# A change to a kernel

A Trainium2 kernel in Tile for eight cores. Each change is traced through the code before it is run; then its result is given, and at the end why.

## The inputs

From the reference program:

~~~python
kernel_name = 'mk_decoder_postln_d1_seqx_r8_18f8ac'
~~~

The reference program's inputs, by name, type and shape, before any split over the cores:

~~~text
x: bfloat16 [4, 256, 256]
ctx_1024: bfloat16 [4, 256, 128]
L0_attn_wq: bfloat16 [256, 256]
L0_attn_wk: bfloat16 [256, 256]
L0_attn_wv: bfloat16 [256, 256]
L0_attn_wo: bfloat16 [256, 256]
L0_attn_rel_pos: bfloat16 [127, 8]
L0_xattn_in_proj_w: bfloat16 [256, 128]
L0_xattn_conv_w: bfloat16 [256, 1, 4]
L0_xattn_conv_b: bfloat16 [256]
L0_xattn_x_proj_w: bfloat16 [40, 256]
L0_xattn_dt_proj_w: bfloat16 [256, 8]
L0_xattn_dt_proj_b: bfloat16 [256]
L0_xattn_A_log: bfloat16 [256, 16]
L0_xattn_D: bfloat16 [256]
L0_ffn_Wr: bfloat16 [256, 4]
L0_ffn_br: bfloat16 [4]
L0_ffn_Wg: bfloat16 [4, 256, 1024]
L0_ffn_Wu: bfloat16 [4, 256, 1024]
L0_ffn_Wd: bfloat16 [4, 1024, 256]
~~~

## The kernel

This version passes the check below.

~~~python
from contextlib import ExitStack
import concourse.bass as bass
import concourse.tile as tile
from concourse import mybir
from concourse.libnrt import get_dma_mask_from_physical
from concourse.replica_groups import get_cc_xor_peer_info
from concourse.libnrt import PhysicalAddress, logical_to_physical_core_id
F32 = mybir.dt.float32
BF = mybir.dt.bfloat16
F16 = mybir.dt.float16
U32 = mybir.dt.uint32
ACT = mybir.ActivationFunctionType
OP = mybir.AluOpType
AX = mybir.AxisListType
GROUP = [list(range(8))]
BATCH = ("core_a", "core_b")
RT8 = 8.0 ** 0.5
def input_shard_spec():
    return {
        "x": (BATCH, None, None),
        "ctx_1024": (BATCH, None, None),
        "L0_xattn_dt_proj_w": ("hbm", None),
        "L0_xattn_dt_proj_b": ("hbm",),
        "L0_xattn_A_log": ("hbm", None),
        "L0_xattn_D": ("hbm",),
    }
def bcast(ap, dim, n):
    a = [list(p) for p in ap.ap]
    a.insert(dim, [0, n])
    return bass.AP(ap.tensor, ap.offset, a)
def peer_of(arm):
    info = get_cc_xor_peer_info(arm.logical, 1, node_id_4=arm.node_id_4)
    return info.peer_pid, info.peer_routing_id, info.peer_dma_mask
def rank0_of(arm):
    src = logical_to_physical_core_id(arm.logical, arm.node_id_4)
    dst = logical_to_physical_core_id(arm.logical - arm.logical % 8, arm.node_id_4)
    pa = PhysicalAddress.from_phys(dst, node_id=arm.node_id_4)
    return pa.pnc, pa.rid, get_dma_mask_from_physical(src, dst)
def kernel(tc: tile.TileContext, ins: dict, outs: list) -> None:
    nc = tc.nc
    v, s, g, pe, sy = nc.vector, nc.scalar, nc.gpsimd, nc.tensor, nc.sync
    out = outs[0]
    I = {k.replace("L0_", ""): a for k, a in ins.items()}
    with (
        tc.tile_pool(name="cst", bufs=1) as P,
        tc.tile_pool(name="psS", bufs=4, space=bass.MemoryType.PSUM) as PS,
        tc.tile_pool(name="psM", bufs=3, space=bass.MemoryType.PSUM) as PM,
        tc.tile_pool(name="psY", bufs=1, space=bass.MemoryType.PSUM) as PY,
        tc.tile_pool(name="dr", bufs=1, space=bass.MemoryType.DRAM) as DR,
        ExitStack() as es,
    ):
        with tc.manual_schedule():
            ctxn = P.tile([128, 2, 128], BF, name="ctxn")
            ipn = P.tile([128, 2, 128], BF, name="ipn")
            xn = P.tile([128, 2, 256], BF, name="xn")
            cw = P.tile([128, 2, 4], BF, name="cw")
            cb = P.tile([128, 2, 1], BF, name="cb")
            xpn = P.tile([40, 2, 128], BF, name="xpn")
            relr = P.tile([127, 8], BF, name="relr")
            wn = {w: P.tile([128, 2, 256], BF, name="n" + w) for w in ("wq", "wk", "wv", "wo")}
            def load_w(eng, w):
                eng.dma_start(wn[w][:], I["attn_" + w][:, :].rearrange("(c p) i -> p c i", p=128))
            sy.dma_start(ctxn[:], I["ctx_1024"][0].rearrange("(c p) d -> p c d", p=128))
            s.dma_start(ipn[:], I["xattn_in_proj_w"][:, :].rearrange("(c p) d -> p c d", p=128))
            sy.dma_start(xn[:], I["x"][0].rearrange("(c p) d -> p c d", p=128))
            s.dma_start(cw[:], I["xattn_conv_w"][:, 0, :].rearrange("(c p) j -> p c j", p=128))
            load_w(sy, "wk")
            s.dma_start(cb[:], I["xattn_conv_b"][:].rearrange("(c p) -> p c", p=128).unsqueeze(2))
            load_w(sy, "wq")
            sy.dma_start(relr[:], I["attn_rel_pos"][:, :])
            sy.dma_start(xpn[:], I["xattn_x_proj_w"][:, :].rearrange("r (c p) -> r c p", p=128))
            load_w(sy, "wo")
            pid = sy.partition_id()
            own = sy.snap((pid % 2) * 128, min_val=0, max_val=128)
            oth = sy.snap(128 - own, min_val=0, max_val=128)
            wg = P.tile([128, 4, 2, 1024], BF, name="wg")
            wu = P.tile([128, 4, 2, 1024], BF, name="wu")
            wd = P.tile([128, 4, 8, 256], BF, name="wd")
            def load_e(e, which):
                for k_, t_, nm_ in (("g", wg, "ffn_Wg"), ("u", wu, "ffn_Wu")):
                    if k_ in which:
                        for c, ro in ((0, own), (1, oth)):
                            sy.dma_start(t_[:, e, c], I[nm_][e][bass.ds(ro, 128), :])
                if "d" in which:
                    sy.dma_start(wd[:, e], I["ffn_Wd"][e].rearrange("(c p) d -> p c d", p=128))
            ident = P.tile([128, 128], BF, name="ident")
            anti = P.tile([128, 128], BF, name="anti")
            clip = P.tile([128, 512], BF, name="clip")
            identf = P.tile([128, 128], F32, name="identf")
            warm = P.tile([128, 512], BF, name="warm")
            v.memset(ident[:], 0.0)
            v.memset(warm[:], 0.0)
            v.memset(anti[:], 0.0)
            v.memset(clip[:], 0.0)
            g.affine_select(out=ident[:], in_=ident[:], compare_op=OP.not_equal, fill=1.0, base=0,
                            pattern=[[-1, 128]], channel_multiplier=1)
            dtn = P.tile([128, 8], BF, name="dtn")
            g.dma_start(dtn[:], I["xattn_dt_proj_w"][:, :])
            par = P.tile([128, 2], BF, name="par")
            g.dma_start(par[:, 0:1], I["xattn_dt_proj_b"][:].unsqueeze(1))
            alog = P.tile([128, 16], BF, name="alog")
            g.dma_start(alog[:], I["xattn_A_log"][:, :])
            g.dma_start(par[:, 1:2], I["xattn_D"][:].unsqueeze(1))
            load_w(g, "wv")
            wr = P.tile([128, 2, 4], BF, name="wr")
            brr = P.tile([1, 4], BF, name="brr")
            g.dma_start(wr[:], I["ffn_Wr"][:, :].rearrange("(c p) e -> p c e", p=128))
            g.dma_start(brr[:], I["ffn_br"][:].unsqueeze(0))
            g.affine_select(out=clip[:], in_=clip[:], compare_op=OP.not_equal, fill=1.0, base=-192,
                            pattern=[[1, 512]], channel_multiplier=-1)
            g.affine_select(out=clip[:, 0:256], in_=clip[:, 0:256], compare_op=OP.is_gt, fill=1.0, base=-192,
                            pattern=[[1, 256]], channel_multiplier=1000)
            g.affine_select(out=clip[:, 256:512], in_=clip[:, 256:512], compare_op=OP.is_gt, fill=1.0, base=126062,
                            pattern=[[-1, 256]], channel_multiplier=-1000)
            g.affine_select(out=anti[:], in_=anti[:], compare_op=OP.not_equal, fill=1.0, base=-127,
                            pattern=[[1, 128]], channel_multiplier=1)
            gp = g.partition_id()
            gh = g.snap(gp % 2, min_val=0, max_val=1)
            go = g.snap(1 - gh, min_val=0, max_val=1)
            gown = g.snap(gh * 128, min_val=0, max_val=128)
            goth = g.snap(128 - gown, min_val=0, max_val=128)
            gr0 = g.snap(gh * 384, min_val=0, max_val=384)
            gr1 = g.snap(gh * 128 + 128, min_val=0, max_val=256)
            qsgn = P.tile([128, 1], F32, name="qsgn")
            ksgn = P.tile([128, 1], F32, name="ksgn")
            kone = P.tile([128, 1], F32, name="kone")
            ones = P.tile([1, 256], BF, name="ones")
            mhalf = P.tile([128, 1], F32, name="mhalf")
            iota4 = P.tile([128, 4], F32, name="iota4")
            Tq = P.tile([128, 2, 32, 4, 8], BF, name="Tq")
            Tk = P.tile([128, 2, 32, 4, 8], BF, name="Tk")
            VA = P.tile([128, 2, 32, 17], BF, name="VA")
            Mp = P.tile([128, 8, 4, 32], BF, name="Mp")
            lg = P.tile([128, 8], F32, name="lg")
            rx = P.tile([128, 128], F32, name="rx")
            every = P.tile([128, 8, 256], BF, name="every")
            v.memset(ones[:], 1.0)
            v.memset(mhalf[:], -0.5)
            for e in range(4):
                v.memset(iota4[:, e:e + 1], float(e))
            v.memset(lg[:], -3.0e38)
            v.memset(Tk[:, :, :, 3, :], 0.0)
            v.memset(Tq[:, :, :, 3, :], 0.0)
            v.memset(VA[:, :, :, 16:17], 1.0)
            v.memset(Mp[:], 0.0)
            dAb = [P.tile([128, 2, 256], F32, name="dA%d" % i) for i in range(5)]
            for t in dAb:
                v.memset(t[:, :, 0:1], 0.0)
            vp = v.partition_id()
            vown = v.snap((vp % 2) * 128, min_val=0, max_val=128)
            voth = v.snap(128 - vown, min_val=0, max_val=128)
            def heat(n, pool=PM, tag="m"):
                pw_ = pool.tile([128, 512], F32, name="pheat", tag=tag)
                for _ in range(n):
                    pe.matmul(pw_[:], lhsT=warm[:, 0:128], rhs=warm[:], start=True, stop=True)
            heat(5)
            v.tensor_copy(identf[:], ident[:])
            i4 = identf[:].rearrange("p (a r d) -> p a r d", a=4, r=4)
            v.tensor_reduce(out=qsgn[:], in_=i4[:, :, 1, :], axis=AX.XY, op=OP.add, negate=True)
            v.tensor_reduce(out=ksgn[:], in_=i4[:, :, 2, :], axis=AX.XY, op=OP.add, negate=True)
            v.tensor_reduce(out=kone[:], in_=i4[:, :, 3, 0:1], axis=AX.XY, op=OP.add)
            v.tensor_tensor(out=ksgn[:], in0=ksgn[:], in1=kone[:], op=OP.add)
            one1 = P.tile([1, 2], F32, name="one1")
            s.activation(one1[:, 0:1], mhalf[0:1], ACT.Tanh)
            pt = PM.tile([128, 4, 128], BF, name="pt", tag="m")
            for c in range(2):
                pe.transpose(pt[:, c], ctxn[:, c], ident[:])
            for c in range(2):
                pe.transpose(pt[:, 2 + c], ipn[:, c], ident[:])
            ctxT = P.tile([128, 4, 128], BF, name="ctxT")
            v.tensor_copy(ctxT[:], pt[:])
            xps = PM.tile([128, 2, 256], F32, name="xps", tag="m")
            for c in range(2):
                pe.matmul(xps[:, c], lhsT=ctxT[:, 2 + c], rhs=ctxT[:, 0:2].rearrange("p c l -> p (c l)"), start=True, stop=True)
            cwf = P.tile([128, 2, 5], F32, name="cwf")
            v.tensor_copy(cwf[:, :, 0:4], cw[:])
            v.tensor_copy(cwf[:, :, 4:5], cb[:])
            parf = P.tile([128, 2], F32, name="parf")
            g.tensor_scalar(out=parf[:, 0:1], in0=par[:, 0:1], scalar1=1.0, scalar2=1.0, op0=OP.mult, op1=OP.mult)
            g.tensor_scalar(out=parf[:, 1:2], in0=par[:, 1:2], scalar1=0.5, scalar2=1.0, op0=OP.mult, op1=OP.mult)
            px = PM.tile([128, 2, 2, 128], BF, name="px", tag="m")
            for c in range(2):
                for o in range(2):
                    pe.transpose(px[:, c, o], xn[:, o, c * 128:(c + 1) * 128], ident[:])
            xT = P.tile([128, 2, 2, 128], BF, name="xT")
            s.activation(xT[:], px[:], ACT.Copy)
            xTo = P.tile([128, 2, 128], BF, name="xTo")
            g.tensor_copy(xTo[:], xT[:, :, bass.ds(gh, 1), :].rearrange("p c a t -> p c (a t)"))
            xres = P.tile([128, 2, 128], BF, name="xres")
            xnf = xn[:].rearrange("p o d -> p (o d)")
            g.tensor_copy(xres[:, 0], xnf[:, bass.ds(gr0, 128)])
            g.tensor_copy(xres[:, 1], xnf[:, bass.ds(gr1, 128)])
            wrf = P.tile([128, 2, 4], F32, name="wrf")
            g.tensor_copy(wrf[:, 0], wr[:, bass.ds(gh, 1), :].rearrange("p a e -> p (a e)"))
            g.tensor_copy(wrf[:, 1], wr[:, bass.ds(go, 1), :].rearrange("p a e -> p (a e)"))
            g.memset(every[:], 0.0)
            cc = es.enter_context(tc.collective(replica_groups=GROUP, shared_outs=[rx[:], every[:]], sems=2))
            wT = {}
            def wtrans(w, eng, pool=PM, tag="m", mid=None):
                pw = pool.tile([128, 2, 256], BF, name="pw", tag=tag)
                for c in range(2):
                    for o in range(2):
                        pe.transpose(pw[:, c, o * 128:(o + 1) * 128], wn[w][:, o, c * 128:(c + 1) * 128], ident[:])
                if w in ("wq", "wk"):
                    t = Tq if w == "wq" else Tk
                    for c in range(2):
                        s.activation(t[:, c, :, 0:3, :], bcast(pw[:, c].rearrange("p (h d) -> p h d", d=8), 2, 3), ACT.Copy)
                        if mid is not None and c == 0:
                            mid()
                    wT[w] = t[:].rearrange("p c h r d -> p c (h r d)")
                elif eng is None:
                    hold["w", w] = pw
                else:
                    t = P.tile([128, 2, 256], BF, name="T" + w)
                    if eng is s:
                        s.activation(t[:], pw[:], ACT.Copy)
                    else:
                        eng.tensor_copy(t[:], pw[:])
                    wT[w] = t[:]
            QT = P.tile([128, 8, 128], BF, name="QT")
            KT = P.tile([128, 8, 256], BF, name="KT")
            QTn = P.tile([128, 8, 128], BF, name="QTn")
            hold = {}
            def qproj(half, pool, tag):
                pq = pool.tile([128, 4, 128], F32, name="pq", tag=tag)
                for i in range(4):
                    t = half * 4 + i
                    for c in range(2):
                        pe.matmul(pq[:, i], lhsT=wT["wq"][:, c, t * 128:(t + 1) * 128], rhs=xTo[:, c], start=c == 0, stop=c == 1)
                hold["q", half] = pq
            def qhigh(half):
                pq = hold["q", half]
                qh = P.tile([128, 4, 128], BF, name="qh", tag="qh", bufs=2)
                s.activation(qh[:], pq[:], ACT.Copy)
                hold["q", half] = (qh, pq)
            def qlow(half):
                qh, pq = hold["q", half]
                sl = slice(half * 4, half * 4 + 4)
                v.scalar_tensor_tensor(out=QT[:, sl], in0=qh[:], scalar=qsgn[:], in1=pq[:], op0=OP.mult, op1=OP.add)
                g.tensor_scalar(out=QTn[:, sl], in0=QT[:, sl], scalar1=-1.0, scalar2=1.0, op0=OP.mult, op1=OP.mult)
            def kproj(i2, pool, tag):
                pk = pool.tile([128, 2, 256], F32, name="pk", tag=tag)
                for i in range(2):
                    t = i2 * 2 + i
                    for c in range(2):
                        pe.matmul(pk[:, i], lhsT=wT["wk"][:, c, t * 128:(t + 1) * 128], rhs=xT[:, c].rearrange("p o t -> p (o t)"), start=c == 0, stop=c == 1)
                hold["k", i2] = pk
            def khigh(i2):
                pk = hold["k", i2]
                kh = P.tile([128, 2, 256], BF, name="kh", tag="kh", bufs=4)
                s.activation(kh[:], pk[:], ACT.Identity, bias=kone[:])
                hold["k", i2] = (kh, pk)
            def klow(i2):
                kh, pk = hold["k", i2]
                v.scalar_tensor_tensor(out=KT[:, i2 * 2:i2 * 2 + 2], in0=kh[:], scalar=ksgn[:], in1=pk[:], op0=OP.mult, op1=OP.add)
            xc = P.tile([128, 2, 256], F32, name="xc")
            th = P.tile([128, 2, 256], F32, name="th", tag="th")
            u = P.tile([128, 2, 256], F32, name="u")
            def conv(c):
                v.tensor_scalar(out=xc[:, c], in0=xps[:, c], scalar1=cwf[:, c, 3:4], scalar2=cwf[:, c, 4:5], op0=OP.mult, op1=OP.add)
                for j in range(1, 4):
                    v.scalar_tensor_tensor(out=xc[:, c, j:], in0=xps[:, c, :256 - j], scalar=cwf[:, c, 3 - j:4 - j],
                                           in1=xc[:, c, j:], op0=OP.mult, op1=OP.add)
            def ctanh(c):
                s.activation(th[:, c], xc[:, c], ACT.Tanh, scale=0.5)
            def silu2(c):
                v.scalar_tensor_tensor(out=u[:, c], in0=th[:, c], scalar=1.0, in1=xc[:, c], op0=OP.add, op1=OP.mult)
            wtrans("wk", s)
            rsum = P.tile([127, 1], F32, name="rsum")
            rsc = P.tile([127, 1], F32, name="rsc")
            rhl = P.tile([127, 2], BF, name="rhl")
            ehl = P.tile([2, 512], BF, name="ehl")
            def relbias():
                pe_ = PS.tile([2, 512], F32, name="pe_", tag="s")
                pe.matmul(pe_[:], lhsT=rhl[:], rhs=clip[0:127, :], start=True, stop=True)
                s.activation(ehl[:], pe_[:], ACT.Copy)
            conv(0)
            v.tensor_reduce(out=rsum[:], in_=relr[:], axis=AX.X, op=OP.add)
            v.tensor_scalar(out=rsc[:], in0=rsum[:], scalar1=RT8 / 8.0, scalar2=None, op0=OP.mult)
            v.tensor_copy(rhl[:, 0:1], rsc[:])
            v.tensor_tensor(out=rhl[:, 1:2], in0=rsc[:], in1=rhl[:, 0:1], op=OP.subtract)
            conv(1)
            heat(3, PS, "s")
            wtrans("wq", s, mid=relbias)
            kproj(0, PS, "s")
            wtrans("wv", None, PS, "s")
            wvT = P.tile([128, 2, 256], BF, name="Twv")
            v.tensor_copy(wvT[:], hold["w", "wv"][:])
            wT["wv"] = wvT[:]
            pxp = PM.tile([128, 2, 40], BF, name="pxp", tag="m")
            for c in range(2):
                pe.transpose(pxp[:, c], xpn[:, c], ident[0:40, 0:40])
            pdt = PY.tile([8, 128], BF, name="pdt", tag="y")
            pe.transpose(pdt[:], dtn[:], ident[:])
            heat(2, PS, "s")
            xpT = P.tile([128, 2, 40], F32, name="xpT")
            dtT = P.tile([8, 128], F32, name="dtT")
            khigh(0)
            ctanh(0)
            s.activation(xpT[:], pxp[:], ACT.Copy, scale=0.5)
            ctanh(1)
            s.activation(dtT[:], pdt[:], ACT.Copy)
            A = P.tile([128, 16], F32, name="A")
            s.activation(A[:], alog[:], ACT.Exp)
            An = P.tile([128, 16], F32, name="An")
            g.tensor_scalar(out=An[:], in0=A[:], scalar1=-1.0, scalar2=1.0, op0=OP.mult, op1=OP.mult)
            qproj(0, PS, "s")
            kproj(1, PM, "m")
            s.activation(one1[:, 1:2], mhalf[0:1], ACT.Softplus)
            qhigh(0)
            khigh(1)
            silu2(0)
            silu2(1)
            klow(0)
            pxd = PY.tile([40, 256], F32, name="pxd", tag="y")
            for c in range(2):
                pe.matmul(pxd[:], lhsT=xpT[:, c], rhs=u[:, c], start=c == 0, stop=c == 1)
            xds = P.tile([40, 256], F32, name="xds")
            v.tensor_copy(xds[:], pxd[:])
            uo = P.tile([128, 256], F32, name="uo")
            g.tensor_copy(uo[:], u[:, bass.ds(gh, 1), :].rearrange("p a l -> p (a l)"))
            kproj(2, PM, "m")
            qproj(1, PM, "m")
            pdl = PY.tile([128, 256], F32, name="pdl", tag="y")
            pe.matmul(pdl[:], lhsT=dtT[:], rhs=xds[0:8, :], start=True, stop=True)
            dt = P.tile([128, 256], F32, name="dt")
            s.activation(dt[:], pdl[:], ACT.Softplus, bias=parf[:, 0:1])
            khigh(2)
            qhigh(1)
            qlow(0)
            klow(1)
            dtu = P.tile([128, 256], F32, name="dtu")
            v.scalar_tensor_tensor(out=dtu[:], in0=dt[:], scalar=0.5, in1=uo[:], op0=OP.mult, op1=OP.mult)
            klow(2)
            qlow(1)
            load_e(0, "g")
            load_e(0, "u")
            ebuf = DR.tile([2, 512], BF, name="ebuf")
            sy.dma_start(ebuf[:, :], ehl[:])
            bias = P.tile([128, 2, 256], BF, name="bias")
            eb = ebuf[:, :]
            sy.dma_start(bias[:], bass.AP(eb.tensor, eb.offset + oth, [[1, 128], [512, 2], [1, 256]]))
            bcd = DR.tile([32, 256], F32, name="bcd")
            sy.dma_start(bcd[:, :], xds[8:40, :])
            Bt, Ct = {}, {}
            bd = bcd[:, :]
            def load_bc(n2, which):
                if which == "B":
                    t = Bt[n2] = P.tile([128, 2, 256], F32, name="Bt", tag="Bt", bufs=5)
                else:
                    t = Ct[n2] = P.tile([128, 2, 256], F32, name="Ct", tag="Ct", bufs=4)
                sy.dma_start(t[:], bass.AP(bd.tensor, bd.offset + ((which == "C") * 16 + n2 * 2) * 256, [[0, 128], [256, 2], [1, 256]]))
            for n2 in range(6):
                load_bc(n2, "B")
                load_bc(n2, "C")
            load_bc(6, "B")
            load_bc(7, "B")
            load_e(0, "d")
            load_e(1, "gud")
            load_bc(6, "C")
            load_bc(7, "C")
            for e in range(2, 4):
                load_e(e, "gud")
            mb = {}
            def m_dA(n2):
                dA = dAb[n2 % 5]
                for i in range(2):
                    n = n2 * 2 + i
                    s.activation(dA[:, i, 1:256], dt[:, 1:256], ACT.Exp, scale=An[:, n:n + 1])
                mb["dA", n2] = dA
            def m_dBu(n2):
                dBu = P.tile([128, 2, 256], F32, name="dBu", tag="dBu", bufs=3)
                g.tensor_tensor(out=dBu[:], in0=bcast(dtu[:], 1, 2), in1=Bt[n2][:], op=OP.mult)
                mb["dBu", n2] = dBu
            def m_scan(n2):
                H = P.tile([128, 2, 256], F32, name="H", tag="H", bufs=2)
                v.tensor_tensor_scan(out=H[:].rearrange("p n l -> p (n l)"), data0=mb["dA", n2][:].rearrange("p n l -> p (n l)"),
                                     data1=mb["dBu", n2][:].rearrange("p n l -> p (n l)"), initial=0.0, op0=OP.mult, op1=OP.add)
                mb["H", n2] = H
            def m_C(n2, eng):
                HC = P.tile([128, 2, 256], F32, name="HC", tag="HC", bufs=3)
                eng.tensor_tensor(out=HC[:], in0=mb["H", n2][:], in1=Ct[n2][:], op=OP.mult)
                mb["HC", n2] = HC
            def m_y(n2):
                if n2 == 0:
                    mb["y"] = PY.tile([128, 256], F32, name="py", tag="y")
                py = mb["y"]
                for i in range(2):
                    n = n2 * 2 + i
                    pe.matmul(py[:], lhsT=identf[:], rhs=mb["HC", n2][:, i], start=n == 0, stop=n == 15)
            S1 = P.tile([128, 8, 4, 256], BF, name="S1")
            banks1 = []
            def p1bias(j):
                ps = PS.tile([128, 2, 256], F32, name="ps", tag="s")
                banks1.append(ps)
                for hl in range(2):
                    pe.matmul(ps[:], lhsT=anti[:], rhs=bcast(bias[:, hl], 1, 2), start=hl == 0, stop=hl == 1)
            def pass1(t2, pair):
                js = (2 * pair, 2 * pair + 1)
                for i in range(2):
                    t = t2 * 2 + i
                    for old in ((True, False) if t2 else (False,)):
                        for j in js:
                            rows = slice(32 * j, 32 * j + 32)
                            pe.matmul(banks1[j][:, i], lhsT=QTn[rows, t - 2] if old else QT[rows, t], rhs=KT[rows, t - 2 * old],
                                      start=False, stop=True, skip_group_check=True)
                for j in js:
                    s.activation(S1[:, t2 * 2:t2 * 2 + 2, j], banks1[j][:], ACT.Copy)
            def maxtree(t0, t1, js=4):
                sl = slice(t0, t1)
                for w in (128, 64, 32, 16):
                    v.tensor_tensor(out=S1[:, sl, 0:js, 0:w], in0=S1[:, sl, 0:js, 0:w], in1=S1[:, sl, 0:js, w:2 * w], op=OP.max)
                v.tensor_reduce(out=Mp[:, sl, 0:js, 24], in_=S1[:, sl, 0:js, 0:16], axis=AX.X, op=OP.max, negate=True)
            QM = P.tile([128, 8, 128], BF, name="QM")
            QMn = P.tile([128, 4, 128], BF, name="QMn")
            def addmax(half):
                pm = PM.tile([128, 4, 128], F32, name="pm", tag="m")
                for i in range(4):
                    t = half * 4 + i
                    pe.matmul(pm[:, i], lhsT=Mp[:, t].rearrange("p a b -> p (a b)"), rhs=ident[:], start=True, stop=True)
                sl = slice(half * 4, half * 4 + 4)
                v.tensor_tensor(out=QM[:, sl], in0=QT[:, sl], in1=pm[:], op=OP.add)
                if half == 0:
                    v.tensor_scalar(out=QMn[:], in0=QM[:, sl], scalar1=-1.0, scalar2=None, op0=OP.mult)
            PT = P.tile([128, 2, 2, 4, 4, 128], F16, name="PT")
            banks2 = {}
            def p2bias(kc, j, pool, tag):
                ps = pool.tile([128, 4, 128], F32, name="ps2", tag=tag)
                banks2[kc, j] = ps
                for hl in range(2):
                    pe.matmul(ps[:], lhsT=bias[:, hl, kc * 128:(kc + 1) * 128], rhs=bcast(anti[:], 1, 4), start=hl == 0, stop=hl == 1)
            def p2scores(kc, th2, pair):
                ks = slice(kc * 128, kc * 128 + 128)
                js = (2 * pair, 2 * pair + 1)
                for i in range(4):
                    t = th2 * 4 + i
                    for old in ((True, False) if th2 else (False,)):
                        for j in js:
                            rows = slice(32 * j, 32 * j + 32)
                            pe.matmul(banks2[kc, j][:, i], lhsT=KT[rows, t - 4 * old, ks], rhs=QMn[rows, i] if old else QM[rows, t],
                                      start=False, stop=True, skip_group_check=True)
                for j in js:
                    s.activation(PT[:, th2, kc, j], banks2[kc, j][:], ACT.Exp, scale=1.0 / RT8)
            ctxs_ = P.tile([128, 2, 256], F32, name="ctxs", tag="th")
            ctxs = ctxs_[:].rearrange("p a (l h d) -> p a l h d", l=2, h=16)
            rec = P.tile([128, 32], F32, name="rec")
            cT = P.tile([128, 2, 2, 128], BF, name="cT")
            pvt = {}
            def pv_mm(th2):
                pctx = (PS if th2 else PM).tile([128, 16, 17], F32, name="pctx", tag="s" if th2 else "m")
                for j in range(4):
                    for i in range(4):
                        h = i * 4 + j
                        for kc in range(2):
                            pe.matmul(pctx[:, h], lhsT=PT[:, th2, kc, j, i], rhs=VA[:, kc, th2 * 16 + h], start=kc == 0, stop=kc == 1)
                pvt[th2] = pctx
            def pv_norm(th2):
                pctx = pvt[th2]
                hs = slice(th2 * 16, th2 * 16 + 16)
                v.reciprocal(rec[:, hs], pctx[:, :, 16])
                v.tensor_tensor(out=ctxs[:, th2].rearrange("p l h d -> p h l d"), in0=pctx[:, :, 0:16].rearrange("p h (l d) -> p h l d", d=8),
                                in1=bcast(bcast(rec[:, hs], 2, 2), 3, 8), op=OP.mult)
            def pv_T(th2):
                pct = PS.tile([128, 128], F32, name="pct", tag="s")
                for hl in range(2):
                    pe.matmul(pct[:], lhsT=ctxs[:, th2, hl].rearrange("p h d -> p (h d)"), rhs=identf[:], start=hl == 0, stop=hl == 1)
                s.activation(cT[:, 0, th2], pct[:], ACT.Copy)
                v.tensor_tensor(out=cT[:, 1, th2], in0=pct[:], in1=cT[:, 0, th2], op=OP.subtract)
            def vproj():
                for o in range(2):
                    pv = PM.tile([128, 256], F32, name="pv", tag="m")
                    for c in range(2):
                        pe.matmul(pv[:], lhsT=xT[:, c, o], rhs=wT["wv"][:, c], start=c == 0, stop=c == 1)
                    pvh = pv[:].rearrange("p (h d) -> p h d", d=8)
                    v.tensor_copy(VA[:, o, :, 0:8], pvh)
                    v.tensor_tensor(out=VA[:, o, :, 8:16], in0=pvh, in1=VA[:, o, :, 0:8], op=OP.subtract)
            m_dBu(0)
            m_dBu(1)
            m_dBu(2)
            for j in range(4):
                p1bias(j)
            for pair in range(2):
                pass1(0, pair)
            vproj()
            wtrans("wo", v)
            woT = P.tile([128, 2, 256], BF, name="woT")
            kproj(3, PM, "m")
            khigh(3)
            klow(3)
            m_dA(0)
            m_dA(1)
            maxtree(0, 2)
            m_scan(0)
            m_C(0, g)
            heat(2, PY, "y")
            for pair in range(2):
                pass1(1, pair)
                heat(1, PY, "y")
            p2bias(0, 0, PM, "m")
            p2bias(0, 1, PM, "m")
            m_scan(1)
            m_C(1, g)
            maxtree(2, 4)
            for pair in range(2):
                pass1(2, pair)
                heat(1, PY, "y")
            pass1(3, 0)
            heat(1, PY, "y")
            addmax(0)
            pass1(3, 1)
            m_dBu(3)
            m_dBu(4)
            g.tensor_copy(woT[:, :, 0:128], wT["wo"][:, :, bass.ds(gown, 128)])
            g.tensor_copy(woT[:, :, 128:256], wT["wo"][:, :, bass.ds(goth, 128)])
            maxtree(4, 6)
            maxtree(6, 8)
            p2bias(0, 2, PS, "s")
            p2scores(0, 0, 0)
            p2bias(0, 3, PS, "s")
            p2scores(0, 0, 1)
            m_dA(2)
            m_scan(2)
            m_C(2, g)
            m_dBu(5)
            m_dA(3)
            m_dA(4)
            p2bias(1, 0, PS, "s")
            p2bias(1, 1, PS, "s")
            addmax(1)
            m_y(0)
            p2scores(0, 1, 0)
            p2scores(0, 1, 1)
            p2scores(1, 0, 0)
            p2bias(1, 2, PM, "m")
            p2bias(1, 3, PM, "m")
            p2scores(1, 0, 1)
            m_dA(5)
            m_y(1)
            m_scan(3)
            m_C(3, v)
            m_dBu(6)
            m_scan(4)
            m_dBu(7)
            m_C(4, g)
            m_y(2)
            m_scan(5)
            m_C(5, v)
            m_dA(6)
            m_y(3)
            m_dA(7)
            p2scores(1, 1, 0)
            pv_mm(0)
            m_scan(6)
            m_C(6, g)
            m_y(4)
            p2scores(1, 1, 1)
            pv_norm(0)
            m_scan(7)
            m_C(7, v)
            m_y(5)
            pv_T(0)
            pv_mm(1)
            heat(2)
            pv_norm(1)
            m_y(6)
            pv_T(1)
            pz = PS.tile([128, 256], F32, name="pz", tag="s")
            pe.matmul(pz[:], lhsT=ident[:], rhs=xres[:].rearrange("p a b -> p (a b)"), start=True, stop=False)
            for c in range(2):
                for hl in range(2):
                    pe.matmul(pz[:], lhsT=cT[:, hl, c], rhs=woT[:, c], start=False, stop=c == 1 and hl == 1)
            m_y(7)
            def layernorm(src, dst, nm, dst2=None):
                st = P.tile([128, 6], F32, name="st" + nm)
                v.bn_stats(st[:], src)
                mv = P.tile([128, 2], F32, name="mv" + nm)
                v.bn_aggr(mv[:], st[:])
                rs = P.tile([128, 1], F32, name="rs" + nm)
                ve = P.tile([128, 1], F32, name="ve" + nm)
                v.tensor_scalar(out=ve[:], in0=mv[:, 1:2], scalar1=1e-5, scalar2=None, op0=OP.add)
                g.tensor_tensor(out=rs[:], in0=ve[:], in1=mhalf[:], op=OP.pow)
                v.tensor_scalar(out=dst, in0=src, scalar1=mv[:, 0:1], scalar2=rs[:], op0=OP.subtract, op1=OP.mult)
                if dst2 is not None:
                    v.tensor_scalar(out=dst2, in0=src, scalar1=mv[:, 0:1], scalar2=rs[:], op0=OP.subtract, op1=OP.mult)
            x1 = P.tile([128, 256], F32, name="x1")
            layernorm(pz[:], x1[:], "1")
            heat(10)
            tg = P.tile([128, 256], F32, name="tg", tag="e1")
            s.activation(tg[:], x1[:], ACT.Tanh, scale=0.5)
            yDn = P.tile([128, 256], F32, name="yDn", tag="e3")
            v.scalar_tensor_tensor(out=yDn[:], in0=uo[:], scalar=parf[:, 1:2], in1=mb["y"][:], op0=OP.mult, op1=OP.add)
            gx = P.tile([128, 256], F32, name="gx", tag="e2")
            for k_, col in ((0, vown), (1, voth)):
                hs_ = slice(k_ * 128, k_ * 128 + 128)
                v.scalar_tensor_tensor(out=gx[:, hs_], in0=yDn[:, bass.ds(col, 128)], scalar=0.5, in1=x1[:, hs_], op0=OP.mult, op1=OP.mult)
            r = P.tile([128, 256], F32, name="r")
            v.scalar_tensor_tensor(out=r[:, 128:256], in0=tg[:, 128:256], scalar=1.0, in1=gx[:, 128:256], op0=OP.add, op1=OP.mult)
            for arm in tc.SwitchCoreId([mybir.EngineType.Pool], n=128):
                p_, rid, mask = peer_of(arm)
                cc.remote_dma(rx[:], r[:, 128:256], remote_sem=cc.sems[0], pid=p_, routing_id=rid, dma_engine_mask=mask)
                cc.wait_inc(cc.sems[0], bin(mask).count("1"), acquire=[rx[:]])
            v.scalar_tensor_tensor(out=r[:, 0:128], in0=tg[:, 0:128], scalar=1.0, in1=gx[:, 0:128], op0=OP.add, op1=OP.mult)
            pr = PM.tile([128, 2, 128], F32, name="pr", tag="m")
            pe.matmul(pr[:, 0], lhsT=r[:, 0:128], rhs=identf[:], start=True, stop=True)
            heat(2)
            pe.matmul(pr[:, 1], lhsT=rx[:], rhs=identf[:], start=True, stop=True)
            z2 = P.tile([128, 256], F32, name="z2")
            v.tensor_tensor(out=z2[:], in0=x1[:], in1=pr[:].rearrange("p a b -> p (a b)"), op=OP.add)
            heat(8)
            x2 = P.tile([128, 256], F32, name="x2")
            x2b = P.tile([128, 256], BF, name="x2b")
            layernorm(z2[:], x2b[:], "2", x2[:])
            px2 = PM.tile([128, 2, 128], BF, name="px2", tag="m")
            for c in range(2):
                pe.transpose(px2[:, c], x2b[:, c * 128:(c + 1) * 128], ident[:])
            x2T = P.tile([128, 2, 128], BF, name="x2T")
            s.activation(x2T[:, 0], px2[:, 0], ACT.Copy)
            v.tensor_copy(x2T[:, 1], px2[:, 1])
            x2n = P.tile([128, 256], F32, name="x2n")
            g.tensor_copy(x2n[:, bass.ds(gown, 128)], x2[:, 0:128])
            g.tensor_copy(x2n[:, bass.ds(goth, 128)], x2[:, 128:256])
            x2f = P.tile([128, 2, 128], F32, name="x2f")
            def router_t():
                px3 = PM.tile([128, 2, 128], F32, name="px3", tag="m")
                for c in range(2):
                    pe.matmul(px3[:, c], lhsT=x2[:, c * 128:(c + 1) * 128], rhs=identf[:], start=True, stop=True)
                v.tensor_copy(x2f[:], px3[:])
            ot = P.tile([128, 4], F32, name="ot")
            def router():
                pl = PM.tile([128, 4], F32, name="pl", tag="m")
                for c in range(2):
                    pe.matmul(pl[:], lhsT=x2f[:, c], rhs=wrf[:, c], start=c == 0, stop=False)
                pe.matmul(pl[:], lhsT=ones[:, 0:128], rhs=brr[:], start=False, stop=True)
                v.tensor_copy(lg[:, 0:4], pl[:])
                mx = P.tile([128, 8], F32, name="mx")
                v.max(mx[:], lg[:])
                ix = P.tile([128, 8], U32, name="ix")
                v.max_index(ix[:], mx[:], lg[:])
                dl = P.tile([128, 4], F32, name="dl")
                v.tensor_scalar(out=dl[:], in0=lg[:, 0:4], scalar1=mx[:, 0:1], scalar2=None, op0=OP.subtract)
                tl = P.tile([128, 4], F32, name="tl")
                s.activation(tl[:], dl[:], ACT.Tanh, scale=0.5)
                ixf = P.tile([128, 1], F32, name="ixf")
                v.tensor_copy(ixf[:], ix[:, 0:1])
                oneh = P.tile([128, 4], F32, name="oneh")
                v.tensor_scalar(out=oneh[:], in0=iota4[:], scalar1=ixf[:], scalar2=None, op0=OP.is_equal)
                hold["r"] = (tl, oneh)
            def router_w():
                tl, oneh = hold["r"]
                dn = P.tile([128, 4], F32, name="dn")
                v.tensor_scalar(out=dn[:], in0=tl[:], scalar1=-1.0, scalar2=1.0, op0=OP.mult, op1=OP.add)
                rd = P.tile([128, 4], F32, name="rd")
                v.reciprocal(rd[:], dn[:])
                el = P.tile([128, 4], F32, name="el")
                v.scalar_tensor_tensor(out=el[:], in0=tl[:], scalar=1.0, in1=rd[:], op0=OP.add, op1=OP.mult)
                den = P.tile([128, 1], F32, name="den")
                v.tensor_reduce(out=den[:], in_=el[:], axis=AX.X, op=OP.add)
                topw = P.tile([128, 1], F32, name="topw")
                v.reciprocal(topw[:], den[:])
                v.tensor_scalar(out=ot[:], in0=oneh[:], scalar1=topw[:], scalar2=None, op0=OP.mult)
            z3 = P.tile([128, 256], F32, name="z3", tag="e2")
            hid, yb = {}, {}
            def gate_up(e, f0, nf):
                pg = PS.tile([128, nf, 128], F32, name="pg", tag="s")
                pu = PS.tile([128, nf, 128], F32, name="pu", tag="s")
                for w_, p_ in ((wg, pg), (wu, pu)):
                    for i in range(nf):
                        f = f0 + i
                        for c in range(2):
                            pe.matmul(p_[:, i], lhsT=w_[:, e, c, f * 128:(f + 1) * 128], rhs=x2T[:, c], start=c == 0, stop=c == 1)
                sg = P.tile([128, nf, 128], BF, name="sg", tag="sg", bufs=2)
                s.activation(sg[:], pg[:], ACT.Silu)
                hT = P.tile([128, nf, 128], BF, name="hT", tag="hT", bufs=4)
                v.tensor_tensor(out=hT[:], in0=sg[:], in1=pu[:], op=OP.mult)
                for i in range(nf):
                    hid[e, f0 + i] = hT[:, i]
            def down(e, f0, nf):
                if f0 == 0:
                    yb[e] = PM.tile([128, 256], F32, name="py2", tag="m")
                for f in range(f0, f0 + nf):
                    pe.matmul(yb[e][:], lhsT=hid[e, f], rhs=wd[:, e, f], start=f == 0, stop=f == 7)
                if f0 + nf == 8:
                    v.scalar_tensor_tensor(out=z3[:], in0=yb[e][:], scalar=ot[:, e:e + 1], in1=(x2n if e == 0 else z3)[:],
                                           op0=OP.mult, op1=OP.add)
            gate_up(0, 0, 4)
            router_t()
            gate_up(0, 4, 4)
            router()
            down(0, 0, 4)
            gate_up(1, 0, 4)
            router_w()
            down(0, 4, 4)
            for e in range(1, 3):
                gate_up(e, 4, 4)
                down(e, 0, 4)
                gate_up(e + 1, 0, 4)
                down(e, 4, 4)
            gate_up(3, 4, 2)
            gate_up(3, 6, 2)
            down(3, 0, 4)
            down(3, 4, 2)
            down(3, 6, 2)
            x3 = P.tile([128, 256], BF, name="x3")
            layernorm(z3[:], x3[:], "3")
            for arm in tc.SwitchCoreId([mybir.EngineType.Pool], n=128):
                p_, rid, mask = rank0_of(arm)
                me = arm.logical % 8
                cc.remote_dma(every[:, me], x3[:], remote_sem=cc.sems[1], pid=p_, routing_id=rid, dma_engine_mask=mask)
                if me == 0:
                    tot = 0
                    for r_ in range(8):
                        src = logical_to_physical_core_id(arm.logical + r_, arm.node_id_4)
                        tot += bin(get_dma_mask_from_physical(src, int(arm.pa.phys))).count("1")
                    cc.wait_inc(cc.sems[1], tot, acquire=[every[:]])
            sy.dma_start(out=out[:, :, :].rearrange("b (h p) d -> p (b h) d", p=128), in_=every[:])
~~~

## The check

Each version is built for the chip and then run in the instruction-level simulator with its race detector on. The run must end, and the outputs must be finite and agree with the reference within bounds. A version can fail by a data race, a semaphore race, a deadlock, NaN or inf, wrong values, a read of memory that it has not written, or a refusal by the build. The simulator fills memory that was never written with NaN and refuses most reads of bytes that still belong to an earlier tile. Tile gives a tile its slot at its first write; tiles of one tag take their slots in the order in which the code first writes them, while other ready work may be reordered; a deadlock over slots is found when the kernel is built.

## Change 1, to the kernel above

~~~diff
--- before.py
+++ after.py
@@ -57,7 +57,7 @@
             cb = P.tile([128, 2, 1], BF, name="cb")
             xpn = P.tile([40, 2, 128], BF, name="xpn")
             relr = P.tile([127, 8], BF, name="relr")
-            wn = {w: P.tile([128, 2, 256], BF, name="n" + w) for w in ("wq", "wk", "wv", "wo")}
+            wn = {w: P.tile([128, 2, 256], BF, name="n" + w, tag="n" + w) for w in ("wq", "wk", "wv", "wo")}
             def load_w(eng, w):
                 eng.dma_start(wn[w][:], I["attn_" + w][:, :].rearrange("(c p) i -> p c i", p=128))
             sy.dma_start(ctxn[:], I["ctx_1024"][0].rearrange("(c p) d -> p c d", p=128))
@@ -369,7 +369,7 @@
                     s.activation(dA[:, i, 1:256], dt[:, 1:256], ACT.Exp, scale=An[:, n:n + 1])
                 mb["dA", n2] = dA
             def m_dBu(n2):
-                dBu = P.tile([128, 2, 256], F32, name="dBu", tag="dBu", bufs=3)
+                dBu = P.tile([128, 2, 256], F32, name="dBu", tag="dBu", bufs=5)
                 g.tensor_tensor(out=dBu[:], in0=bcast(dtu[:], 1, 2), in1=Bt[n2][:], op=OP.mult)
                 mb["dBu", n2] = dBu
             def m_scan(n2):
@@ -495,7 +495,7 @@
             heat(2, PY, "y")
             for pair in range(2):
                 pass1(1, pair)
-                heat(1, PY, "y")
+                heat(2, PY, "y")
             p2bias(0, 0, PM, "m")
             p2bias(0, 1, PM, "m")
             m_scan(1)
@@ -503,48 +503,48 @@
             maxtree(2, 4)
             for pair in range(2):
                 pass1(2, pair)
-                heat(1, PY, "y")
+                heat(2, PY, "y")
             pass1(3, 0)
             heat(1, PY, "y")
+            pass1(3, 1)
             addmax(0)
-            pass1(3, 1)
             m_dBu(3)
             m_dBu(4)
             g.tensor_copy(woT[:, :, 0:128], wT["wo"][:, :, bass.ds(gown, 128)])
             g.tensor_copy(woT[:, :, 128:256], wT["wo"][:, :, bass.ds(goth, 128)])
+            m_dBu(5)
+            m_dBu(6)
             maxtree(4, 6)
             maxtree(6, 8)
+            p2scores(0, 0, 0)
             p2bias(0, 2, PS, "s")
-            p2scores(0, 0, 0)
             p2bias(0, 3, PS, "s")
             p2scores(0, 0, 1)
             m_dA(2)
+            m_dA(3)
+            p2bias(1, 0, PS, "s")
+            addmax(1)
+            p2bias(1, 1, PS, "s")
             m_scan(2)
             m_C(2, g)
-            m_dBu(5)
-            m_dA(3)
-            m_dA(4)
-            p2bias(1, 0, PS, "s")
-            p2bias(1, 1, PS, "s")
-            addmax(1)
+            m_dBu(7)
             m_y(0)
             p2scores(0, 1, 0)
             p2scores(0, 1, 1)
+            m_dA(4)
+            m_dA(5)
             p2scores(1, 0, 0)
             p2bias(1, 2, PM, "m")
             p2bias(1, 3, PM, "m")
             p2scores(1, 0, 1)
-            m_dA(5)
             m_y(1)
             m_scan(3)
             m_C(3, v)
-            m_dBu(6)
             m_scan(4)
-            m_dBu(7)
             m_C(4, g)
             m_y(2)
             m_scan(5)
-            m_C(5, v)
+            m_C(5, g)
             m_dA(6)
             m_y(3)
             m_dA(7)
@@ -560,10 +560,9 @@
             m_y(5)
             pv_T(0)
             pv_mm(1)
-            heat(2)
             pv_norm(1)
+            pv_T(1)
             m_y(6)
-            pv_T(1)
             pz = PS.tile([128, 256], F32, name="pz", tag="s")
             pe.matmul(pz[:], lhsT=ident[:], rhs=xres[:].rearrange("p a b -> p (a b)"), start=True, stop=False)
             for c in range(2):
@@ -593,7 +592,7 @@
             for k_, col in ((0, vown), (1, voth)):
                 hs_ = slice(k_ * 128, k_ * 128 + 128)
                 v.scalar_tensor_tensor(out=gx[:, hs_], in0=yDn[:, bass.ds(col, 128)], scalar=0.5, in1=x1[:, hs_], op0=OP.mult, op1=OP.mult)
-            r = P.tile([128, 256], F32, name="r")
+            r = P.tile([128, 256], F32, name="r", tag="nwv")
             v.scalar_tensor_tensor(out=r[:, 128:256], in0=tg[:, 128:256], scalar=1.0, in1=gx[:, 128:256], op0=OP.add, op1=OP.mult)
             for arm in tc.SwitchCoreId([mybir.EngineType.Pool], n=128):
                 p_, rid, mask = peer_of(arm)
@@ -604,10 +603,10 @@
             pe.matmul(pr[:, 0], lhsT=r[:, 0:128], rhs=identf[:], start=True, stop=True)
             heat(2)
             pe.matmul(pr[:, 1], lhsT=rx[:], rhs=identf[:], start=True, stop=True)
-            z2 = P.tile([128, 256], F32, name="z2")
+            z2 = P.tile([128, 256], F32, name="z2", tag="nwk")
             v.tensor_tensor(out=z2[:], in0=x1[:], in1=pr[:].rearrange("p a b -> p (a b)"), op=OP.add)
             heat(8)
-            x2 = P.tile([128, 256], F32, name="x2")
+            x2 = P.tile([128, 256], F32, name="x2", tag="nwq")
             x2b = P.tile([128, 256], BF, name="x2b")
             layernorm(z2[:], x2b[:], "2", x2[:])
             px2 = PM.tile([128, 2, 128], BF, name="px2", tag="m")
~~~

### Trace

1. The hunks in order.
 - `wn` tiles get an explicit `tag="n" + w`: tags nwq, nwk, nwv, nwo in pool `P` (bufs=1).
 - `dBu`: bufs 3 to 5.
 - `heat(1, PY, "y")` becomes `heat(2, ...)` inside the loops around `pass1(1, ...)` and `pass1(2, ...)`: PY bank.
 - `pass1(3, 1)` goes before `addmax(0)`; `m_dBu(5)` and `m_dBu(6)` go before the last two maxtrees.
 - `p2scores(0, 0, 0)` goes before `p2bias(0, 2, ...)`; `addmax(1)` goes between `p2bias(1, 0)` and `p2bias(1, 1)` and ahead of `m_scan(2)`.
 - `m_dA(3)`, `m_dA(4)`, `m_dA(5)` and `m_dBu(7)` move; `m_C(5, v)` becomes `m_C(5, g)`.
 - The late `heat(2)` in PM goes away; `pv_T(1)` goes before `m_y(6)`.
 - `r`, `z2`, `x2` take tags nwv, nwk, nwq.

2. Tag sharing. Each `wn` tile is 2·256·2 = 1024 bytes; `r`, `z2` and `x2` are 256·4 = 1024 bytes, so no slot grows. Could a later tile take bytes that are still read? `wn["wv"]`, `wn["wk"]` and `wn["wq"]` are read only by `pe.transpose(pw[...], wn[w][...], ident[:])` in their own `wtrans`, all issued before the scans. `r` is first written after `gx`, `z2` after `pr`, `x2` in the second layernorm. No later tile takes these tags, and the later write of `r` covers only `r[:, 0:128]`, so the remote DMA out of `r[:, 128:256]` has no later overwriter. The receive buffers `rx` and `every` keep their own tags.

3. SBUF space. Growth is 2·2048 − 3·1024 = 1024 bytes, but the pool is large, so it is summed per partition with 32-byte padding.
 - Early loads ctxn..relr 2656, wn 4096, wg/wu/wd 49152: 55904.
 - ident..warm 3072, small loads 160, sign/ones/iota 672: 59808.
 - Tq, Tk, VA, Mp, lg, rx, every 17056; dA 10240: 87104.
 - one1..wrf 3232, Two and Twv 2048, QT/KT/QTn 8192, qh 2048, kh 4096: 106720.
 - xc, th, u 6144; rsum..ehl 1120; xpT..An 960; xds, uo, dt, dtu 4096; bias 1024: 120064.
 - Bt 10240, Ct 8192, dBu 10240, H 4096, HC 6144: 158976.
 - S1 16384, QM/QMn 3072, PT 16384, rec/cT 1152, woT 1024: 196992.
 - layernorm smalls 384; x1, tg, yDn, gx 4096; x2b, x2T 1024; x2n, x2f 2048; router smalls 384; sg 2048, hT 4096; x3 512: 211584.
 The Trainium skill puts the usable part at about 208 KiB, 212992 bytes. That leaves 1408 bytes, so it fits, narrowly.

4. `dBu` slots. Tiles 0..4 take slots 0..4. `m_dBu(5)` needs dBu(0) free, after `m_scan(0)`; `m_dBu(6)` needs dBu(1), after `m_scan(1)`. Both scans come earlier on Vector. `m_dBu(7)` needs dBu(2): it follows `m_C(2, g)`, which itself waits for `m_scan(2)`. With three buffers the move would have put `m_dBu(5)` ahead of its releasing scan on a queue that feeds it; five remove that.

5. Is there a cycle through the sync queue? Its order is ... B4, C4, B5, C5, B6, B7, load_e, C6, C7. `Bt` has 5 slots: B5 waits for `m_dBu(0)`, B6 for `m_dBu(1)`, B7 for `m_dBu(2)`. `Ct` has 4: C4 waits for `m_C(0)`, C5 for `m_C(1)`, C6 for `m_C(2)`, C7 for `m_C(3)`. GpSimd now stops at `m_dBu(6)` for B6, which sits behind C4 and C5. Their releases, `m_C(0, g)` and `m_C(1, g)`, stand earlier on GpSimd. C6 is behind B6 and B7, and waits only for `m_C(2)`, after `m_dBu(6)`. No cycle here.

6. `dA` rotation `dAb[n2 % 5]`. `m_dA(5)` rewrites buffer 0, read by `m_scan(0)`; `m_dA(6)` buffer 1, `m_scan(1)`; `m_dA(7)` buffer 2, `m_scan(2)`. Each scan precedes the rewrite in the code, and each `m_dA(k)` for k = 2..7 precedes `m_scan(k)`: dA2 before scan 2, dA4 and dA5 before scan 3.

7. Score order. `p2scores(0, 0, 0)` reads `banks2[0, 0]` and `banks2[0, 1]`, set by the PM `p2bias` calls, and `QM[:, 0:4]`, set by `addmax(0)`. It has no use for bank (0,2). `p2scores(0, 0, 1)` follows both remaining biases. `p2scores(0, 1, ...)` reads QM 4..7 and QMn; `addmax(1)` still stands before it. `p2scores(1, 0, 0)` follows `p2bias(1, 1)`.

8. PSUM slots. PS: the four `banks1` tiles are last read by the `pass1(3, ...)` copies, then four p2bias tiles follow, as before. PM: (0,0), (0,1), pm0, then pm1 in the slot pm0 gives up; (1,2) and (1,3) come after exps of `p2scores(0, 1, 0)` release (0,0) and (0,1), or in pm1's slot; pctx takes the remaining one. PY: all heats finish on the tensor queue before `py`; the second matmul of a heat rewrites the same tile with start=True. Adjacent row tiles still go to different banks, since `pass1` and `p2scores` keep one bank per j.

9. Can `addmax(1)` ahead of `m_scan(2)` stall? Vector waits for pm1 on the tensor queue, behind `p2scores(0, 0, 1)` and `p2bias(1, 0)`. Those need QM 0..3 (earlier on Vector) and the Scalar copies of `pass1(3, ...)`. The maxtrees that fill `Mp[4:8]` are earlier on Vector. Scalar's later `m_dA(7)` wait on scan 2 feeds none of them.

10. H and HC chains. H (2): scan 4 needs `m_C(2)`, scan 5 `m_C(3, v)`, scan 6 `m_C(4, g)`, scan 7 `m_C(5, g)`. HC (3): C3 needs `m_y(0)`, C4 `m_y(1)`, C5 `m_y(2)`, C6 `m_y(3)`, C7 `m_y(4)`. The tensor queue has y2 and y3 before pv_mm(0) and y4 after it; pv_mm(0) needs only exps and VA. C5 on GpSimd follows C4, and y2 needs only C2. `H`, `Ct` and `HC` are SBUF, so GpSimd may run it.

11. Tail. `pv_T(1)` reads ctxs half 1 from `pv_norm(1)`, which stands before it; `pv_norm(1)` on Vector is behind C7, which needs y4, earlier on the tensor queue. `pct`, `pctx`, `pct`, `pz` keep their PS order. The removed heat wrote an unread tile.

12. Weighing. Only order, buffer counts and shared slots change; the arithmetic is the same. The riskiest new wait is `m_dBu(6)` on B6 ahead of `m_C(2, g)`; it is closed by `m_C(1, g)` standing earlier and by `bufs=5`. Second is the space margin of 1408 bytes. The forecast is a pass.

Verdict before the run: it passes the check (chance of passing: 90 in 100).

### Result

The version passed the check.

## Why change 1 passed

A near version was refused by the build:

~~~text
ValueError: Not enough space for pool "cst" with 209.625 kb per partition, max_allocated=0 in MemoryType.SB. There was 207.8740234375 kb per partition left
Pool allocated at kernel.py:59
~~~

From that version to this one:

~~~diff
--- before.py
+++ after.py
@@ -58,5 +58,5 @@
             xpn = P.tile([40, 2, 128], BF, name="xpn")
             relr = P.tile([127, 8], BF, name="relr")
-            wn = {w: P.tile([128, 2, 256], BF, name="n" + w) for w in ("wq", "wk", "wv", "wo")}
+            wn = {w: P.tile([128, 2, 256], BF, name="n" + w, tag="n" + w) for w in ("wq", "wk", "wv", "wo")}
             def load_w(eng, w):
                 eng.dma_start(wn[w][:], I["attn_" + w][:, :].rearrange("(c p) i -> p c i", p=128))
@@ -593,5 +593,5 @@
                 hs_ = slice(k_ * 128, k_ * 128 + 128)
                 v.scalar_tensor_tensor(out=gx[:, hs_], in0=yDn[:, bass.ds(col, 128)], scalar=0.5, in1=x1[:, hs_], op0=OP.mult, op1=OP.mult)
-            r = P.tile([128, 256], F32, name="r")
+            r = P.tile([128, 256], F32, name="r", tag="nwv")
             v.scalar_tensor_tensor(out=r[:, 128:256], in0=tg[:, 128:256], scalar=1.0, in1=gx[:, 128:256], op0=OP.add, op1=OP.mult)
             for arm in tc.SwitchCoreId([mybir.EngineType.Pool], n=128):
@@ -604,8 +604,8 @@
             heat(2)
             pe.matmul(pr[:, 1], lhsT=rx[:], rhs=identf[:], start=True, stop=True)
-            z2 = P.tile([128, 256], F32, name="z2")
+            z2 = P.tile([128, 256], F32, name="z2", tag="nwk")
             v.tensor_tensor(out=z2[:], in0=x1[:], in1=pr[:].rearrange("p a b -> p (a b)"), op=OP.add)
             heat(8)
-            x2 = P.tile([128, 256], F32, name="x2")
+            x2 = P.tile([128, 256], F32, name="x2", tag="nwq")
             x2b = P.tile([128, 256], BF, name="x2b")
             layernorm(z2[:], x2b[:], "2", x2[:])
~~~

The version's tightest point is SBUF space in pool `cst`. It adds two `dBu` buffers of 2048 bytes (`bufs=5`). `tag="n" + w` with `r` on `nwv`, `z2` on `nwk` and `x2` on `nwq` takes 3 × 1024 = 3072 bytes back, because both tiles of each pair are 1024 bytes per partition and the tag's slot does not grow.

The near version has those three tiles on slots of their own. Its message asks for 209.625 kb against 207.8740234375 kb left, that is 214656 bytes against 212863: over by 1793. Taking off 3072 gives 211584, which leaves 1279. The rule comes from the code (bufs=1, one slot per shared tag) and the message (the limit).

The sharing is safe for the data: `wn["wv"]`, `wn["wk"]` and `wn["wq"]` are last read by the transposes in `wtrans`, long before the first writes of `r`, `z2` and `x2`, and Tile holds a slot's new writer until the old tile's accessors are done. The moved waits also close: with `bufs=5`, `m_dBu(5)` and `m_dBu(6)` take the slots that scans 0 and 1 release, and both scans stand earlier in the code.

On a chip. No chip run of this version is shown, and a pass in the simulator leaves that open.

The trace in hindsight. The forecast was right. Steps 2 and 3 decided it: the shared tags, and a sum of 211584 bytes, which is exactly the message's 209.625 kb less the 3072 that sharing saves.

One number in step 3 is false: "212992 bytes. That leaves 1408 bytes". The message gives 207.8740234375 kb, 212863 bytes, so 1279 remain; the Trainium skill's figure of about 208 KiB is only approximate here. Step 12 repeats "1408 bytes" and has the same fault. Its "Only order, buffer counts and shared slots change" is also too narrow: as step 1 lists, `m_C(5)` moves from Vector to GpSimd, two heats grow and one goes away.

The result settles the doubts over the `Bt`/`Ct` queue, the H and HC chains, and `addmax(1)` ahead of `m_scan(2)`: the build found no cycle and the run ended. Step 12 ranked the space margin second; the near version shows that this risk was real, since without the sharing the build refuses the pool.

To carry over. When a change deepens a buffer in a nearly full SBUF pool and puts late tiles on the tags of dead ones, sum the whole pool with and without the sharing, then check each old tile's last read against the new tile's first write.
